# A change to a kernel

A Trainium2 kernel in Tile for eight cores. Each change is traced through the code before it is run; then its result is given, and at the end why.

## The inputs

From the reference program:

~~~python
kernel_name = 'mk_metaformer_d1_conv_nhwc384_47ad5f'
~~~

The reference program's inputs, by name, type and shape, before any split over the cores:

~~~text
x: bfloat16 [4, 32, 32, 384]
L0_conv_w_q: bfloat16 [384, 384]
L0_conv_b_q: bfloat16 [384]
L0_conv_w_off0: bfloat16 [3, 3, 64, 384]
L0_conv_b_off0: bfloat16 [384]
L0_conv_ln_g: bfloat16 [384]
L0_conv_ln_b: bfloat16 [384]
L0_conv_w_offp: bfloat16 [64, 2]
L0_conv_w_k: bfloat16 [384, 384]
L0_conv_b_k: bfloat16 [384]
L0_conv_w_v: bfloat16 [384, 384]
L0_conv_b_v: bfloat16 [384]
L0_conv_w_out: bfloat16 [384, 384]
L0_conv_b_out: bfloat16 [384]
L0_conv_rpe: bfloat16 [63, 63, 6]
L0_ffn_gate_w: bfloat16 [384, 4]
L0_ffn_gate_b: bfloat16 [4]
L0_ffn_w1: bfloat16 [4, 384, 1536]
L0_ffn_b1: bfloat16 [4, 1536]
L0_ffn_w2: bfloat16 [4, 1536, 384]
L0_ffn_b2: bfloat16 [4, 384]
~~~

## The kernel

This version passes the check below. Lines that stand in the diff are not repeated here, as marked.

~~~python
import numpy as np
import concourse.bass as bass
from concourse import mybir
from concourse.libnrt import PhysicalAddress, get_dma_mask_from_physical, logical_to_physical_core_id
BF = mybir.dt.bfloat16
F32 = mybir.dt.float32
HF = mybir.dt.float16
I32 = mybir.dt.int32
AF = mybir.ActivationFunctionType
OP = mybir.AluOpType
AX = mybir.AxisListType
PSUM = bass.MemoryType.PSUM
NKX, NU, WW = 64, 96, 34
HSTRIDE = NKX * NU * WW
GROWS = 33 * 32
def input_shard_spec():
    return {
        "x": (("core_a", "core_b"), None, None, None),
        "L0_conv_w_k": (None, "hbm"),
        "L0_conv_w_v": (None, "hbm"),
        "L0_conv_b_k": ("hbm",),
        "L0_conv_b_v": ("hbm",),
        "L0_conv_rpe": (None, None, "hbm"),
    }
def _consts():
    p = np.arange(128)
    c = np.zeros((2, 128, 96), np.float32)
    gb = np.broadcast_to((np.arange(6) * GROWS + 32) * 128.0, (128, 4, 6))
    hb = np.broadcast_to(np.arange(3) * float(HSTRIDE), (128, 4, 3))
    for hh in range(2):
        ref = np.zeros((128, 4, 6, 2), np.float32)
        for t in range(4):
            ref[:, t, :, 0] = (p % 32)[:, None]
            ref[:, t, :, 1] = (16 * hh + 4 * t + p // 32)[:, None]
        c[hh] = np.concatenate([ref.reshape(128, 48), gb.reshape(128, 24), hb.reshape(128, 12), np.zeros((128, 12))], 1)
    return c
def _upsample():
    a = np.zeros((25, 98), np.float32)
    for v in range(98):
        u = v - 46
        if u > 0:
# ... lines 42 to 47 stand in the diff
        ps = cc.remote_sem_update_broadcast(passed).ins
        for arm in tc.SwitchCoreId([mybir.EngineType.Pool], n=512):
            lg = arm.logical % 128
            me = logical_to_physical_core_id(lg, arm.node_id_4, trn_type="TRN2")
            sib = logical_to_physical_core_id(lg ^ 1, arm.node_id_4, trn_type="TRN2")
            mask = get_dma_mask_from_physical(me, sib)
            pa = PhysicalAddress.from_phys(sib)
            n = 0
            for d, s in transfers:
                cc.remote_dma(d, s, remote_sem=arrived, pid=pa.pnc, routing_id=arm.pa.rid, dma_engine_mask=mask)
                n += bin(mask).count("1")
        cc.wait_inc(arrived, n, acquire=[d for d, _ in transfers])
        cc.wait_inc(passed, ps.remote_sem_inc(), acquire=[d for d, _ in transfers])
def kernel(tc, ins, outs):
    nc = tc.nc
    V, S, G, T = nc.vector, nc.scalar, nc.gpsimd, nc.tensor
    W = {k.replace("L0_conv_", "c_").replace("L0_ffn_", "f_"): v for k, v in ins.items()}
    x = W["x"]
    out = outs[0]
    pid = nc.partition_id()
    hh = pid % 2
# ... lines 69 to 76 stand in the diff
    es = contextlib.ExitStack()
    with es:
        cp = es.enter_context(tc.tile_pool(name="const", bufs=1))
        ps = es.enter_context(tc.tile_pool(name="psum", bufs=1, space=PSUM))
# ... lines 81 to 100 stand in the diff
                vb = cp.tile([128, 3], BF, name=nm + "_b")
                G.dma_start(out=vb[:], in_=W[nm].rearrange("(k p) -> p k", p=128))
# ... lines 103 to 117 stand in the diff
        for j in range(2):
            G.dma_start(out=woff[j * 64:j * 64 + 64, :], in_=W["c_w_offp"][:, :])
# ... lines 120 to 149 stand in the diff
        gj = ap_.tile([25, 288], HF, name="gj")
        V.tensor_copy(gj[:], gj_ps[0:25, 0:288])
        f2_ps = pM("f2_ps")
        for h in range(3):
            T.matmul(f2_ps[0:96, h * 98:(h + 1) * 98], gj[:, h * 96:(h + 1) * 96], ups[:, 0:98], start=True, stop=True)
        F2 = ap_.tile([96, 3, 98], HF, name="F2")
        V.tensor_copy(F2[:], f2_ps[0:96, 0:294].rearrange("p (h v) -> p h v", h=3))
        TBv = TB[:].rearrange("a b -> (a b)").rearrange("(h k u w) -> h u k w", h=3, k=64, u=96)
# ... lines 158 to 217 stand in the diff
            o_ps = pM("o_ps")
            for tap in range(9):
                ky, kx = tap // 3, tap % 3
                T.matmul(o_ps[:].rearrange("p (y x) -> p y x", y=16), wc[:, c, tap, :], qh[:, c, ky:ky + 16, kx:kx + 32], start=(tap == 0), stop=(tap == 8))
            S.activation(o_sb[:, c, :], o_ps[:], AF.Identity, bias=vecs["c_b_off0"][:, c:c + 1])
            V.tensor_scalar(o_h[:, c, :], o_ps[:], vecs["c_b_off0"][:, c:c + 1], None, op0=OP.add)
        mu_ps = pM("mu_ps")
        for c in range(3):
            T.matmul(mu_ps[:], ones[:], o_h[:, c, :], start=(c == 0), stop=(c == 2))
        d_sb = ap_.tile([128, 3, 512], F32, name="d_sb", tag="qp")
        d2 = ap_.tile([128, 3, 512], HF, name="d2")
        for c in range(3):
            V.scalar_tensor_tensor(out=d_sb[:, c, :], in0=mu_ps[:], scalar=-1.0 / 384, in1=o_sb[:, c, :], op0=OP.mult, op1=OP.add)
            S.activation(d2[:, c, :], d_sb[:, c, :], AF.Square, scale=0.0625)
        var_ps = pM("var_ps")
        for c in range(3):
            T.matmul(var_ps[:], ones[:], d2[:, c, :], start=(c == 0), stop=(c == 2))
# ... lines 235 to 253 stand in the diff
        with tc.issue_after(tanh.ins):
            S.preload_act_table_set("natural_log_exp_and_others")
        V.scalar_tensor_tensor(out=pos[:], in0=th[:], scalar=16.0, in1=cst[:, 0:48], op0=OP.mult, op1=OP.add)
        def floor_clip(fl, src, n, lo, hi):
            ii = wp.tile([128, n], I32, name="ff_i")
            V.tensor_copy(ii[:], src)
            V.tensor_copy(fl, ii[:])
            gt = wp.tile([128, n], F32, name="ff_g")
            V.tensor_tensor(gt[:], fl, src, op=OP.is_gt)
            V.tensor_tensor(fl, fl, gt[:], op=OP.subtract)
            V.tensor_scalar(fl, fl, lo, hi, op0=OP.max, op1=OP.min)
        qc = ap_.tile([128, 48], F32, name="qc")
        V.tensor_scalar(qc[:], pos[:], -0.5, -1.0, op0=OP.add, op1=OP.max)
        V.tensor_scalar(qc[:], qc[:], 32.0, None, op0=OP.min)
        fl = ap_.tile([128, 48], F32, name="fl")
        floor_clip(fl[:], qc[:], 48, 0.0, 30.0)
        fl3 = fl[:].rearrange("p (a t) -> p a t", t=2)
        ixf = ap_.tile([128, 24], F32, name="ixf")
        V.scalar_tensor_tensor(out=ixf[:], in0=fl3[:, :, 1], scalar=32.0 * 128, in1=cst[:, 48:72], op0=OP.mult, op1=OP.add)
        V.scalar_tensor_tensor(out=ixf[:], in0=fl3[:, :, 0], scalar=128.0, in1=ixf[:], op0=OP.mult, op1=OP.add)
        ix = ap_.tile([128, 24], I32, name="ix")
        V.tensor_copy(ix[:], ixf[:])
        tw = ap_.tile([128, 2, 48], F32, name="tw")
        u = ap_.tile([128, 48], F32, name="u")
        V.tensor_tensor(u[:], qc[:], fl[:], op=OP.subtract)
        for i in range(2):
            ui = wp.tile([128, 48], F32, name="ui")
            vi = wp.tile([128, 48], F32, name="vi")
            V.tensor_scalar(ui[:], u[:], 1.0 - i, None, op0=OP.add)
            V.tensor_scalar(vi[:], u[:], -1.0, 1.0 + i, op0=OP.mult, op1=OP.add)
            V.tensor_tensor(ui[:], ui[:], vi[:], op=OP.min)
            V.tensor_scalar(tw[:, i, :], ui[:], 0.0, None, op0=OP.max)
        tw4 = tw[:].rearrange("p i (a t) -> p i a t", t=2)
        cw = ap_.tile([128, 4, 24], F32, name="cw")
        for i in range(4):
            V.tensor_tensor(cw[:, i, :], tw4[:, i // 2, :, 0], tw4[:, i % 2, :, 1], op=OP.mult)
        def windows(half, pp):
            sc = ap_.tile([128, 4, 3, 2], F32, name=f"sc{half}")
            V.tensor_copy(sc[:], pp[:].rearrange("p (t j s) -> p t j s", t=4, j=6)[:, :, bass.ds(hh * 3, 3), :])
            V.tensor_scalar(sc[:], sc[:], -1.0, 47.0, op0=OP.mult, op1=OP.add)
            V.tensor_scalar(sc[:], sc[:], 0.0, 63.0, op0=OP.max, op1=OP.min)
            scf = sc[:].rearrange("p t h s -> p (t h s)")
            f2 = ap_.tile([128, 24], F32, name=f"f2{half}")
            floor_clip(f2[:], scf, 24, 0.0, 63.0)
            r2 = ap_.tile([128, 24], F32, name=f"r2{half}")
            V.tensor_tensor(r2[:], scf, f2[:], op=OP.subtract)
            f23 = f2[:].rearrange("p (a s) -> p a s", s=2)
            bf = ap_.tile([128, 12], F32, name=f"bf{half}")
            V.scalar_tensor_tensor(out=bf[:], in0=f23[:, :, 0], scalar=float(NU * WW), in1=cst[:, 72:84], op0=OP.mult, op1=OP.add)
            V.scalar_tensor_tensor(out=bf[:], in0=f23[:, :, 1], scalar=float(WW), in1=bf[:], op0=OP.mult, op1=OP.add)
            bi = ap_.tile([128, 12], I32, name=f"bi{half}")
            V.tensor_copy(bi[:], bf[:])
            m2 = ap_.tile([128, 24], F32, name=f"m2{half}")
# ... lines 307 to 324 stand in the diff
        nc.sync.dma_start(out=xo[:], in_=x[0].rearrange("y x c -> (y x) c")[bass.ds(hh * 512, 512), :].rearrange("(t p) c -> p t c", p=128))
        wo = []
        for nm, r0, n in (("wo0", own, 128), ("wo1", own + 128, 64), ("wo2", oth, 128), ("wo3", oth + 128, 64)):
            t = cp.tile([n, 384], BF, name=nm)
            nc.sync.dma_start(out=t[:], in_=W["c_w_out"][bass.ds(r0, n), :])
            wo.append(t)
# ... lines 331 to 356 stand in the diff
                T.matmul(kv_ps[0:64, 128:256], wkv[:, k, 0, 128:192], xx[:, k, t * 128:(t + 1) * 128], start=(k == 0), stop=(k == 2))
            for k in range(3):
                T.matmul(kv_ps[:, 256:448], xx[:, k, t * 128:(t + 1) * 128], wkv[:, k, 1, :], start=(k == 0), stop=(k == 2))
            S.activation(kT0[:, tt * 128:(tt + 1) * 128], kv_ps[:, 0:128], AF.Identity, bias=bq8[:, 1, 0:1], scale=0.125)
# ... lines 361 to 367 stand in the diff
            for j in range(6):
                G.indirect_dma_start(out=gt_[:, j, :, :].rearrange("p k c -> p (k c)"), out_offset=None, in_=D[:, :],
                                     in_offset=bass.IndirectOffsetOnAxis(ap=ix[:, t * 6 + j:t * 6 + j + 1], axis=1))
            a0 = wp.tile([128, 6, 64], F32, name="a0", tag="a0")
            a1 = wp.tile([128, 6, 64], F32, name="a1", tag="a1")
            xs = wp.tile([128, 6, 64], HF, name="xs")
            wv = [cw[:, i, t * 6:t * 6 + 6].unsqueeze(2).broadcast_to([128, 6, 64]) for i in range(4)]
            V.tensor_tensor(a0[:], gt_[:, :, 0, :], wv[0], op=OP.mult)
# ... lines 376 to 382 stand in the diff
        acc = [ap_.tile([128, 1024], F32, name=f"acc{h}", tag=("xt", "xnT", "wc")[h]) for h in range(3)]
        def unit(half, h, t, wn, O):
            bi, m2, r2 = wn
            kt = kT0[64 * h:64 * h + 64, :] if h < 2 else kT1[:, :]
            qv = qo0[64 * h:64 * h + 64, :] if h < 2 else qo1[:, :]
            tt = half * 4 + t
            col = t * 3 + h
            win = wp.tile([128, 33, 34], HF, name="win", bufs=6)
            G.indirect_dma_start(out=win[:].rearrange("p y x -> p (y x)"), out_offset=None, in_=TB[:, :],
                                 in_offset=bass.IndirectOffsetOnAxis(ap=bi[:, col:col + 1], axis=1))
            L0 = wp.tile([128, 33, 32], HF, name="L0", bufs=2)
            L = wp.tile([128, 33, 32], HF, name="L", bufs=3)
            S.activation(L0[:], win[:, :, 0:32], AF.Copy, scale=m2[:, 2 * col:2 * col + 1])
            V.scalar_tensor_tensor(out=L[:], in0=win[:, :, 1:33], scalar=r2[:, 2 * col:2 * col + 1], in1=L0[:], op0=OP.mult, op1=OP.add)
            dg = wp.tile([128, 2, 128], HF, name="dg", bufs=3)
            V.tensor_scalar(dg[:, 0, :], idb[:], m2[:, 2 * col + 1:2 * col + 2], None, op0=OP.mult)
            V.tensor_scalar(dg[:, 1, :], idb[:], r2[:, 2 * col + 1:2 * col + 2], None, op0=OP.mult)
            Sp = pS("Sp")
            for i in range(3):
                for mh in range(2):
                    dst = Sp[:, mh * 512:(mh + 1) * 512]
                    if i == 0:
                        T.matmul(dst, kt[:, tt * 128:(tt + 1) * 128], qv[:, mh * 512:(mh + 1) * 512], start=True, stop=False)
                    else:
                        T.matmul(dst.rearrange("p (y x) -> p y x", y=16), dg[:, i - 1, :], L[:, 16 * mh + i - 1:16 * mh + i + 15, :], start=False, stop=(i == 2))
            P = wp.tile([128, 1024], BF, name="P", bufs=3)
# ... lines 409 to 473 stand in the diff
        sc = cp.tile([128, 4, 4], F32, name="gsc")
        V.tensor_tensor(sc[:], g_ps[:, 0:16].rearrange("p (t e) -> p t e", t=4), gbb[:].unsqueeze(1).broadcast_to([128, 4, 4]), op=OP.add)
        mx = cp.tile([128, 4], F32, name="gmx")
        V.tensor_reduce(mx[:], sc[:], axis=AX.X, op=OP.max)
# ... lines 478 to 484 stand in the diff
        pr = cp.tile([128, 4, 4], F32, name="gpr")
        V.tensor_tensor(pr[:], ex[:], sm[:].unsqueeze(2).broadcast_to([128, 4, 4]), op=OP.mult)
        rk = cp.tile([128, 4, 4], F32, name="grk")
        V.memset(rk[:], 0.0)
        cm = cp.tile([128, 4], F32, name="gcm")
        for e in range(4):
            for f in range(4):
                if f != e:
                    V.tensor_tensor(cm[:], pr[:, :, f], pr[:, :, e], op=OP.is_ge if f < e else OP.is_gt)
                    V.tensor_tensor(rk[:, :, e], rk[:, :, e], cm[:], op=OP.add)
        mk = cp.tile([128, 4, 4], F32, name="gmk")
        V.tensor_scalar(mk[:], rk[:], 1.5, None, op0=OP.is_lt)
        V.tensor_tensor(mk[:], mk[:], pr[:], op=OP.mult)
        V.tensor_reduce(sm[:], mk[:], axis=AX.X, op=OP.add)
        V.tensor_scalar(sm[:], sm[:], 1e-9, None, op0=OP.add)
        V.reciprocal(sm[:], sm[:])
# ... lines 501 to 507 stand in the diff
            b_ps = pM("b_ps")
            T.matmul(b_ps[:, 0:384], mT[:, t * 128:(t + 1) * 128], b2[:], start=True, stop=True)
            V.tensor_tensor(tt_[:, t, :], tt_[:, t, :], b_ps[:, 0:384], op=OP.add)
        obs = [fp.tile([128, 384], BF, name=f"ob{t}") for t in range(4)]
# ... lines 512 to 522 stand in the diff
                    T.matmul(y_ps[:, 0:384], hT[:, m, t * 128:(t + 1) * 128], w2[e][:, m, :], start=(m == 0), stop=(m == 11))
                V.scalar_tensor_tensor(out=obs[t][:] if e == 3 else tt_[:, t, :], in0=y_ps[:, 0:384], scalar=mk[:, t, e:e + 1], in1=tt_[:, t, :], op0=OP.mult, op1=OP.add)
# ... lines 525 to 531 stand in the diff
~~~

## The check

Each version is built for the chip and then run in the instruction-level simulator with its race detector on. The run must end, and the outputs must be finite and agree with the reference within bounds. A version can fail by a data race, a semaphore race, a deadlock, NaN or inf, wrong values, a read of memory that it has not written, or a refusal by the build. The simulator fills memory that was never written with NaN and refuses most reads of bytes that still belong to an earlier tile. Tile gives a tile its slot at its first write; tiles of one tag take their slots in the order in which the code first writes them, while other ready work may be reordered; a deadlock over slots is found when the kernel is built.

## Change 1, to the kernel above

~~~diff
--- before.py
+++ after.py
@@ -42,6 +42,11 @@
             for i in range(25):
                 a[i, v] = max(0.0, 1.0 - abs(u / 2.0 - (i + 1)))
     return a
+def _consts2():
+    c = np.zeros((128, 226), np.float32)
+    c[:, :128] = np.eye(128)
+    c[:25, 128:] = _upsample()
+    return c
 def pair_exchange(tc, nc, transfers):
     with tc.collective(replica_groups=[list(range(8))], shared_outs=[d for d, _ in transfers], sems=2) as cc:
         arrived, passed = cc.sems
@@ -69,8 +74,7 @@
     own = hh * 192
     oth = 192 - hh * 192
     cst_d = nc.inline_tensor(_consts(), name="cst_tab")
-    ups_d = nc.inline_tensor(_upsample(), name="ups_tab")
-    idn_d = nc.inline_tensor(np.eye(128, dtype=np.float32), name="idn_tab")
+    cin_d = nc.inline_tensor(_consts2(), name="cin_tab")
     D = nc.dram_tensor("samp_tab", [6 * GROWS // 2, 256], HF)
     TB = nc.dram_tensor("bias_tab", [3 * HSTRIDE // 1088, 1088], HF)
     import contextlib
@@ -81,20 +85,29 @@
         def pS(name="pS"):
             return ps.tile([128, 1024], F32, name=name, tag="S", bufs=2)
         def pO(name="pO"):
-            return ps.tile([128, 1024], F32, name=name, tag="O", bufs=1)
+            return ps.tile([128, 1024], F32, name=name, tag="O", bufs=2)
         def pM(name="pM"):
-            return ps.tile([128, 512], F32, name=name, tag="M", bufs=2)
+            return pO(name)[:, 0:512]
         fa = es.enter_context(contextlib.ExitStack())
         ap_ = fa.enter_context(tc.tile_pool(name="front", bufs=1))
         wp = fa.enter_context(tc.tile_pool(name="work", bufs=2))
+        cin = cp.tile([128, 226], F32, name="cin")
+        S.dma_start(out=cin[:], in_=cin_d[:])
+        S.preload_act_table_set("natural_log_exp_and_others")
         xt = ap_.tile([128, 8, 384], BF, name="xt")
         xg = x[0].rearrange("y x c -> (y x) c").rearrange("(t p) c -> p t c", p=128)
         for i in range(4):
             nc.sync.dma_start(out=xt[:, 2 * i:2 * i + 2, :], in_=xg[:, 2 * i:2 * i + 2, :])
-        idf = cp.tile([128, 128], F32, name="idf")
-        G.dma_start(out=idf[:], in_=idn_d[:])
         wq = ap_.tile([128, 3, 384], BF, name="wq")
         nc.sync.dma_start(out=wq[:], in_=W["c_w_q"].rearrange("(k p) c -> p k c", p=128))
+        wc = ap_.tile([128, 3, 9, 128], BF, name="wc")
+        G.memset(wc[:], 0.0)
+        qp = ap_.tile([128, 3, 34, 34], HF, name="qp")
+        G.memset(qp[:, :, 0:34:33, :], 0.0)
+        G.memset(qp[:, :, 1:33, 0:34:33], 0.0)
+        for j in range(6):
+            nc.sync.dma_start(out=wc[(j % 2) * 64:(j % 2) * 64 + 64, j // 2, :, (j % 2) * 64:(j % 2) * 64 + 64],
+                              in_=W["c_w_off0"][:, :, :, j * 64:j * 64 + 64].rearrange("a b i o -> i (a b) o"))
         vecs = {}
         with nc.allow_non_contiguous_dma(reason="small vectors"):
             for nm in ("c_b_q", "c_b_off0", "c_ln_g", "c_ln_b"):
@@ -103,15 +116,8 @@
                 vf = cp.tile([128, 3], F32, name=nm + "_f")
                 G.tensor_copy(vf[:], vb[:])
                 vecs[nm] = vf
-        wc = ap_.tile([128, 3, 9, 128], BF, name="wc")
-        V.memset(wc[:], 0.0)
-        for j in range(6):
-            nc.sync.dma_start(out=wc[(j % 2) * 64:(j % 2) * 64 + 64, j // 2, :, (j % 2) * 64:(j % 2) * 64 + 64],
-                              in_=W["c_w_off0"][:, :, :, j * 64:j * 64 + 64].rearrange("a b i o -> i (a b) o"))
         cst = ap_.tile([128, 96], F32, name="cst")
         G.dma_start(out=cst[:], in_=cst_d[bass.ds(hh, 1), :, :].rearrange("o p c -> (o p) c"))
-        ups32 = ap_.tile([25, 98], F32, name="ups32")
-        G.dma_start(out=ups32[:], in_=ups_d[:])
         rp = ap_.tile([25, 25, 3], BF, name="rp")
         G.dma_start(out=rp[:], in_=W["c_rpe"][0:25, 0:25, :])
         woff = ap_.tile([128, 2], BF, name="woff")
@@ -120,30 +126,83 @@
         wqo = ap_.tile([128, 3, 192], BF, name="wqo")
         G.dma_start(out=wqo[:], in_=W["c_w_q"][:, bass.ds(own, 192)].rearrange("(k p) c -> p k c", p=128))
         bb = ap_.tile([128, 2, 2], BF, name="bb")
-        V.memset(bb[:], 0.0)
+        G.memset(bb[:], 0.0)
         for i, (src, o) in enumerate(((W["c_b_q"], own), (W["c_b_k"], 0))):
             G.dma_start(out=bb[:, i, 0:1], in_=src[bass.ds(o, 128)].rearrange("(p o) -> p o", o=1))
             G.dma_start(out=bb[0:64, i, 1:2], in_=src[bass.ds(o + 128, 64)].rearrange("(p o) -> p o", o=1))
-        wkv = ap_.tile([128, 3, 2, 192], BF, name="wkv")
-        for i, nm in enumerate(("c_w_k", "c_w_v")):
-            nc.sync.dma_start(out=wkv[:, :, i, :], in_=W[nm].rearrange("(k p) c -> p k c", p=128))
-        idb = cp.tile([128, 128], HF, name="idb")
-        V.tensor_copy(idb[:], idf[:])
-        ups = ap_.tile([25, 98], BF, name="ups")
-        V.tensor_copy(ups[:], ups32[:])
-        ones = cp.tile([128, 128], BF, name="ones")
-        V.memset(ones[:], 1.0)
-        epsv = cp.tile([128, 3], F32, name="epsv")
-        for i, e in enumerate((1e-6, 1e-3, 1e-5)):
-            V.memset(epsv[:, i:i + 1], e)
-        wo12 = ap_.tile([128, 3, 12], BF, name="wo12")
+        wo12 = ap_.tile([128, 3, 12], F32, name="wo12")
         G.memset(wo12[:], 0.0)
         for j in range(6):
             G.tensor_copy(wo12[(j % 2) * 64:(j % 2) * 64 + 64, j // 2, 2 * j:2 * j + 2], woff[(j % 2) * 64:(j % 2) * 64 + 64, :])
         bq8 = ap_.tile([128, 2, 2], F32, name="bq8")
         G.tensor_copy(bq8[:, 0, :], bb[:, 0, :])
         G.tensor_scalar(bq8[:, 1, :], bb[:, 1, :], 0.125, None, op0=OP.mult)
-        S.preload_act_table_set("natural_log_exp_and_others")
+        va = ap_.tile([128, 8, 3, 128], HF, name="va")
+        G.memset(va[:, :, :, 64:128], 1.0)
+        at_snd = cp.tile([128, 2, 512], HF, name="at_snd")
+        G.memset(at_snd[64:128, 1, :], 0.0)
+        e_t = cp.tile([128, 16], F32, name="e_t")
+        G.memset(e_t[:], 2.718281828459045)
+        ones = cp.tile([128, 128], BF, name="ones")
+        V.memset(ones[:], 1.0)
+        epsv = cp.tile([128, 3], F32, name="epsv")
+        for i, e in enumerate((1e-6, 1e-3, 1e-5)):
+            V.memset(epsv[:, i:i + 1], e)
+        idf = cin[:, 0:128]
+        idb = cp.tile([128, 128], HF, name="idb")
+        V.tensor_copy(idb[:], idf)
+        xn = ap_.tile([128, 8, 384], HF, name="xn")
+        xnT = ap_.tile([128, 3, 1024], HF, name="xnT")
+        def ln_stats(tiles, ei, tag):
+            n = len(tiles)
+            mv = cp.tile([128, n, 2], F32, name=tag + "mv")
+            for i, t in enumerate(tiles):
+                st = cp.tile([128, 6], F32, name=f"{tag}st{i}")
+                V.bn_stats(st[:], t)
+                V.bn_aggr(mv[:, i, :], st[:])
+            rs = cp.tile([128, n], F32, name=tag + "rs")
+            S.activation(rs[:], mv[:, :, 1], AF.Ln, bias=epsv[:, ei:ei + 1])
+            S.activation(rs[:], rs[:], AF.Exp, scale=-0.5)
+            nm = cp.tile([128, n], F32, name=tag + "nm")
+            V.scalar_tensor_tensor(out=nm[:], in0=mv[:, :, 0], scalar=-1.0, in1=rs[:], op0=OP.mult, op1=OP.mult)
+            return mv, rs, nm
+        Dv = D[:].rearrange("a b -> (a b)").rearrange("(g r d c) -> g r d c", g=6, d=2, c=64)
+        for half in range(2):
+            tiles = range(4 * half, 4 * half + 4)
+            mv, rs, nm = ln_stats([xt[:, t, :] for t in tiles], 0, f"lnc{half}")
+            for i, t in enumerate(tiles):
+                if t % 2:
+                    S.activation(xn[:, t, :], xt[:, t, :], AF.Identity, scale=rs[:, i:i + 1], bias=nm[:, i:i + 1])
+                else:
+                    V.tensor_scalar(xn[:, t, :], xt[:, t, :], mv[:, i, 0:1], rs[:, i:i + 1], op0=OP.subtract, op1=OP.mult)
+                if t % 2:
+                    for i2 in (t - 1, t):
+                        for dy in range(2):
+                            r0 = i2 * 128 + 32 * (1 - dy)
+                            nc.sync.dma_start(out=Dv[:, r0:r0 + 128, dy, :].rearrange("g p c -> p g c"), in_=xn[:, i2, :].rearrange("p (g c) -> p g c", g=6))
+            for k in range(3):
+                tp = ps.tile([128, 1024], HF, name="tp", tag="O", bufs=2)
+                for i, t in enumerate(tiles):
+                    T.transpose(tp[:, i * 128:(i + 1) * 128], xn[:, t, k * 128:(k + 1) * 128], idb[:])
+                if k % 2:
+                    V.tensor_copy(xnT[:, k, half * 512:(half + 1) * 512], tp[:, 0:512])
+                else:
+                    S.copy(xnT[:, k, half * 512:(half + 1) * 512], tp[:, 0:512])
+        qh = ap_.tile([128, 3, 18, 34], HF, name="qh")
+        for c in range(3):
+            q_ps = pS("q_ps")
+            for half in range(2):
+                for k in range(3):
+                    T.matmul(q_ps[:, half * 512:(half + 1) * 512], wq[:, k, c * 128:(c + 1) * 128], xnT[:, k, half * 512:(half + 1) * 512], start=(k == 0), stop=(k == 2))
+                dst = qp[:, c, 1 + 16 * half:17 + 16 * half, 1:33]
+                src = q_ps[:, half * 512:(half + 1) * 512].rearrange("p (y x) -> p y x", y=16)
+                if half:
+                    V.tensor_scalar(dst, src, vecs["c_b_q"][:, c:c + 1], None, op0=OP.add)
+                else:
+                    S.activation(dst, src, AF.Identity, bias=vecs["c_b_q"][:, c:c + 1])
+            V.tensor_copy(qh[:, c, :, :], qp[:, c, bass.ds(hh * 16, 18), :])
+        ups = ap_.tile([25, 98], BF, name="ups")
+        V.tensor_copy(ups[:], cin[0:25, 128:226])
         gj_ps = pM("gj_ps")
         for h in range(3):
             T.matmul(gj_ps[0:25, h * 96:(h + 1) * 96], rp[:, :, h], ups[:, 0:96], start=True, stop=True)
@@ -158,60 +217,8 @@
         def hankel(h):
             a = F2[:, h, :]
             return bass.AP(a.tensor, a.offset, [list(a.ap[0]), [1, 64], [1, 34]])
-        xn = ap_.tile([128, 8, 384], HF, name="xn")
-        xnT = ap_.tile([128, 3, 1024], HF, name="xnT")
-        def ln_stats(src, tiles, ei, tag):
-            n = len(tiles)
-            mv = cp.tile([128, n, 2], F32, name=tag + "mv")
-            for i, t in enumerate(tiles):
-                st = wp.tile([128, 6], F32, name=tag + "st")
-                V.bn_stats(st[:], src[:, t, :])
-                V.bn_aggr(mv[:, i, :], st[:])
-            rs = cp.tile([128, n], F32, name=tag + "rs")
-            S.activation(rs[:], mv[:, :, 1], AF.Ln, bias=epsv[:, ei:ei + 1])
-            S.activation(rs[:], rs[:], AF.Exp, scale=-0.5)
-            nm = cp.tile([128, n], F32, name=tag + "nm")
-            V.scalar_tensor_tensor(out=nm[:], in0=mv[:, :, 0], scalar=-1.0, in1=rs[:], op0=OP.mult, op1=OP.mult)
-            return mv, rs, nm
-        Dv = D[:].rearrange("a b -> (a b)").rearrange("(g r d c) -> g r d c", g=6, d=2, c=64)
-        for half in range(2):
-            tiles = range(4 * half, 4 * half + 4)
-            mv, rs, nm = ln_stats(xt, tiles, 0, f"lnc{half}")
-            for i, t in enumerate(tiles):
-                if t % 2:
-                    S.activation(xn[:, t, :], xt[:, t, :], AF.Identity, scale=rs[:, i:i + 1], bias=nm[:, i:i + 1])
-                else:
-                    V.tensor_scalar(xn[:, t, :], xt[:, t, :], mv[:, i, 0:1], rs[:, i:i + 1], op0=OP.subtract, op1=OP.mult)
-                if t % 2:
-                    for i2 in (t - 1, t):
-                        for dy in range(2):
-                            r0 = i2 * 128 + 32 * (1 - dy)
-                            nc.sync.dma_start(out=Dv[:, r0:r0 + 128, dy, :].rearrange("g p c -> p g c"), in_=xn[:, i2, :].rearrange("p (g c) -> p g c", g=6))
-            for k in range(3):
-                tp = ps.tile([128, 1024], HF, name="tp", tag="M", bufs=2)
-                for i, t in enumerate(tiles):
-                    T.transpose(tp[:, i * 128:(i + 1) * 128], xn[:, t, k * 128:(k + 1) * 128], idb[:])
-                if k % 2:
-                    V.tensor_copy(xnT[:, k, half * 512:(half + 1) * 512], tp[:, 0:512])
-                else:
-                    S.copy(xnT[:, k, half * 512:(half + 1) * 512], tp[:, 0:512])
         for h in range(3):
             nc.sync.dma_start(out=TBv[h], in_=hankel(h))
-        qp = ap_.tile([128, 3, 34, 34], HF, name="qp")
-        V.memset(qp[:], 0.0)
-        qh = ap_.tile([128, 3, 18, 34], HF, name="qh")
-        for c in range(3):
-            q_ps = pS("q_ps")
-            for half in range(2):
-                for k in range(3):
-                    T.matmul(q_ps[:, half * 512:(half + 1) * 512], wq[:, k, c * 128:(c + 1) * 128], xnT[:, k, half * 512:(half + 1) * 512], start=(k == 0), stop=(k == 2))
-                dst = qp[:, c, 1 + 16 * half:17 + 16 * half, 1:33]
-                src = q_ps[:, half * 512:(half + 1) * 512].rearrange("p (y x) -> p y x", y=16)
-                if half:
-                    V.tensor_scalar(dst, src, vecs["c_b_q"][:, c:c + 1], None, op0=OP.add)
-                else:
-                    S.activation(dst, src, AF.Identity, bias=vecs["c_b_q"][:, c:c + 1])
-            V.tensor_copy(qh[:, c, :, :], qp[:, c, bass.ds(hh * 16, 18), :])
         o_sb = ap_.tile([128, 3, 512], F32, name="o_sb")
         o_h = ap_.tile([128, 3, 512], HF, name="o_h")
         for c in range(3):
@@ -235,19 +242,15 @@
         rstd = ap_.tile([128, 512], F32, name="rstd")
         S.activation(rstd[:], var_ps[:], AF.Ln, scale=256.0 / 384, bias=epsv[:, 1:2])
         S.activation(rstd[:], rstd[:], AF.Exp, scale=-0.5)
-        ge = ap_.tile([128, 3, 512], HF, name="ge")
-        gl = ap_.tile([128, 3, 512], HF, name="gl")
+        gf = ap_.tile([128, 3, 512], F32, name="gf")
         for c in range(3):
             z = wp.tile([128, 512], F32, name="z", tag="a0")
             V.tensor_tensor(z[:], d_sb[:, c, :], rstd[:], op=OP.mult)
-            gf = wp.tile([128, 512], F32, name="gf", tag="a1")
-            S.activation(gf[:], z[:], AF.Gelu, scale=vecs["c_ln_g"][:, c:c + 1], bias=vecs["c_ln_b"][:, c:c + 1])
-            G.tensor_copy(ge[:, c, :], gf[:])
-            V.tensor_tensor(gl[:, c, :], gf[:], ge[:, c, :], op=OP.subtract)
+            S.activation(gf[:, c, :], z[:], AF.Gelu, scale=vecs["c_ln_g"][:, c:c + 1], bias=vecs["c_ln_b"][:, c:c + 1])
         off_ps = pM("off_ps")
         for t in range(4):
-            for i in range(6):
-                T.matmul(off_ps[:, t * 12:(t + 1) * 12], (ge if i < 3 else gl)[:, i % 3, t * 128:(t + 1) * 128], wo12[:, i % 3, :], start=(i == 0), stop=(i == 5))
+            for i in range(3):
+                T.matmul(off_ps[:, t * 12:(t + 1) * 12], gf[:, i, t * 128:(t + 1) * 128], wo12[:, i, :], start=(i == 0), stop=(i == 2))
         pos = ap_.tile([128, 48], F32, name="pos")
         th = ap_.tile([128, 48], F32, name="th")
         tanh = S.activation(th[:], off_ps[:, 0:48], AF.Tanh)
@@ -307,18 +310,22 @@
             V.tensor_scalar(m2[:], r2[:], -1.0, 1.0, op0=OP.mult, op1=OP.add)
             return bi, m2, r2
         win_a = windows(0, pos)
-        qo0 = ap_.tile([128, 1024], HF, name="qo0", tag="d2")
+        qo0 = ap_.tile([128, 1024], HF, name="qo0")
         qo1 = ap_.tile([64, 1024], HF, name="qo1", tag="wq")
         for lo, n, dst, bc in ((0, 128, qo0, 0), (128, 64, qo1, 1)):
             q_ps = pS("qo_ps")
             for k in range(3):
                 for half in range(2):
                     T.matmul(q_ps[0:n, half * 512:(half + 1) * 512], wqo[:, k, lo:lo + n], xnT[:, k, half * 512:(half + 1) * 512], start=(k == 0), stop=(k == 2))
-            S.activation(dst[:], q_ps[0:n, :], AF.Identity, bias=bq8[0:n, 0, bc:bc + 1])
+            with tc.issue_after(tanh.ins):
+                S.activation(dst[:], q_ps[0:n, :], AF.Identity, bias=bq8[0:n, 0, bc:bc + 1])
+        wkv = ap_.tile([128, 3, 2, 192], BF, name="wkv")
+        for i, nm in enumerate(("c_w_k", "c_w_v")):
+            nc.sync.dma_start(out=wkv[:, :, i, :], in_=W[nm].rearrange("(k p) c -> p k c", p=128))
         bvb = cp.tile([128, 192], BF, name="bvb")
         nc.sync.dma_start(out=bvb[:], in_=W["c_b_v"].rearrange("(o c) -> o c", o=1).broadcast_to([128, 192]))
-        bob = cp.tile([128, 384], BF, name="bob")
-        nc.sync.dma_start(out=bob[:], in_=W["c_b_out"].rearrange("(o c) -> o c", o=1).broadcast_to([128, 384]))
+        bo = cp.tile([1, 384], BF, name="bo")
+        nc.sync.dma_start(out=bo[:], in_=W["c_b_out"].rearrange("(o c) -> o c", o=1))
         gbb = cp.tile([128, 4], BF, name="gbb")
         nc.sync.dma_start(out=gbb[:], in_=W["f_gate_b"].rearrange("(o c) -> o c", o=1).broadcast_to([128, 4]))
         xo = cp.tile([128, 4, 384], BF, name="xo")
@@ -331,26 +338,27 @@
         gwb = cp.tile([128, 3, 4], BF, name="gwb")
         nc.sync.dma_start(out=gwb[:], in_=W["f_gate_w"].rearrange("(k p) e -> p k e", p=128))
         gw = cp.tile([128, 3, 4], F32, name="gw")
-        G.tensor_copy(gw[:], gwb[:])
-        b1b = cp.tile([128, 4, 12], BF, name="b1b")
-        with nc.allow_non_contiguous_dma(reason="small"):
-            nc.sync.dma_start(out=b1b[:], in_=W["f_b1"].rearrange("e (k p) -> p e k", p=128))
+        b1b = cp.tile([48, 128], BF, name="b1b")
+        nc.sync.dma_start(out=b1b[:], in_=W["f_b1"].rearrange("e (k p) -> (e k) p", p=128))
+        b1h = cp.tile([48, 128], HF, name="b1h")
         b1 = cp.tile([128, 4, 12], F32, name="b1")
-        G.tensor_copy(b1[:], b1b[:])
         b2 = cp.tile([4, 384], BF, name="b2")
         nc.sync.dma_start(out=b2[:], in_=W["f_b2"][:, :])
-        w1 = [cp.tile([128, 3, 1536], BF, name=f"w1_{e}") for e in range(4)]
-        w2 = [cp.tile([128, 12, 384], BF, name=f"w2_{e}") for e in range(4)]
-        for e in range(4):
-            nc.sync.dma_start(out=w1[e][:], in_=W["f_w1"][e].rearrange("(k p) h -> p k h", p=128))
-        for e in range(4):
-            nc.sync.dma_start(out=w2[e][:], in_=W["f_w2"][e].rearrange("(k p) d -> p k d", p=128))
+        w1, w2 = [None] * 4, [None] * 4
+        for e in range(2):
+            w1[e] = cp.tile([128, 3, 1536], BF, name=f"w1_{e}")
+            w2[e] = cp.tile([128, 12, 384], BF, name=f"w2_{e}")
+        def load_w(e, i, after=None):
+            w = (w1, w2)[i][e]
+            if after is not None:
+                V.tensor_copy(w[0:1, 0, 0:1], after)
+            src = W["f_w1"][e].rearrange("(k p) h -> p k h", p=128) if i == 0 else W["f_w2"][e].rearrange("(k p) d -> p k d", p=128)
+            nc.sync.dma_start(out=w[:], in_=src)
+        load_w(0, 0)
         kT0 = ap_.tile([128, 1024], HF, name="kT0", tag="o_h")
         kT1 = ap_.tile([64, 1024], HF, name="kT1", tag="rstd")
-        va = ap_.tile([128, 8, 3, 128], HF, name="va", tag="xn")
-        V.memset(va[:, :, :, 64:128], 1.0)
         def keys_values(xx, t, tt):
-            kv_ps = pM("kv_ps")
+            kv_ps = pS("kv_ps")
             for k in range(3):
                 T.matmul(kv_ps[:, 0:128], wkv[:, k, 0, 0:128], xx[:, k, t * 128:(t + 1) * 128], start=(k == 0), stop=(k == 2))
             for k in range(3):
@@ -361,7 +369,7 @@
             S.activation(kT1[:, tt * 128:(tt + 1) * 128], kv_ps[0:64, 128:256], AF.Identity, bias=bq8[0:64, 1, 1:2], scale=0.125)
             V.tensor_tensor(va[:, tt, :, 0:64], kv_ps[:, 256:448].rearrange("p (h c) -> p h c", h=3), bvb[:].rearrange("p (h c) -> p h c", h=3), op=OP.add)
         xsT = ap_.tile([128, 3, 512], HF, name="xsT", tag="o_sb")
-        xsP = ap_.tile([128, 3, 512], HF, name="xsP", tag="ge")
+        xsP = ap_.tile([128, 3, 512], HF, name="xsP")
         posP = ap_.tile([128, 48], F32, name="posP")
         def sample(t):
             gt_ = wp.tile([128, 6, 4, 64], HF, name="gath", bufs=2)
@@ -376,7 +384,7 @@
             for i in range(1, 4):
                 V.tensor_tensor(a1[:], gt_[:, :, i, :], wv[i], op=OP.mult)
                 V.tensor_tensor((xs if i == 3 else a0)[:], a0[:], a1[:], op=OP.add)
-            tp = ps.tile([128, 1024], HF, name="tp", tag="M", bufs=2)
+            tp = ps.tile([128, 1024], HF, name="tp", tag="S", bufs=2)
             for k in range(3):
                 T.transpose(tp[:, k * 128:(k + 1) * 128], xs[:].rearrange("p g c -> p (g c)")[:, k * 128:(k + 1) * 128], idb[:])
             S.copy(xsT[:, :, t * 128:(t + 1) * 128], tp[:, 0:384].rearrange("p (k n) -> p k n", k=3))
@@ -409,65 +417,93 @@
             S.activation(P[:], Sp[:], AF.Exp)
             for mh in range(2):
                 T.matmul(O[:, mh * 512:(mh + 1) * 512], va[:, tt, h, :], P[:, mh * 512:(mh + 1) * 512], start=(t == 0), stop=(t == 3))
-        O = pO()
+        O0, O1 = pO("O0"), pO("O1")
         for t in range(4):
             sample(t)
             keys_values(xsT, t, t)
-            unit(0, 0, t, win_a, O)
-        V.tensor_copy(acc[0][:], O[:])
+            unit(0, 0, t, win_a, O0)
+            unit(0, 1, t, win_a, O1)
         pair_exchange(tc, nc, [(xsP[:].rearrange("p k n -> p (k n)"), xsT[:].rearrange("p k n -> p (k n)")), (posP[:], pos[:])])
-        for h in (1, 2):
-            O = pO()
-            for t in range(4):
-                unit(0, h, t, win_a, O)
-            V.tensor_copy(acc[h][:], O[:])
+        V.tensor_copy(acc[0][:], O0[:])
+        V.tensor_copy(acc[1][:], O1[:])
+        O = pO()
+        for t in range(4):
+            unit(0, 2, t, win_a, O)
+        V.tensor_copy(acc[2][:], O[:])
         win_b = windows(1, posP)
         for t in range(4):
             keys_values(xsP, t, 4 + t)
+        G.tensor_copy(gw[:], gwb[:])
+        G.tensor_copy(b1h[:], b1b[:])
+        b1_ps = ps.tile([128, 1024], HF, name="b1_ps", tag="S", bufs=2)
+        T.transpose(b1_ps[:, 0:48], b1h[:], idb[0:48, 0:48])
+        V.tensor_copy(b1[:].rearrange("p e k -> p (e k)"), b1_ps[:, 0:48])
+        fin = [[ap_.tile([128, 512], F32, name=f"fin{h}{i}", tag=f"fin{i}", bufs=2) for i in range(2)] for h in range(3)]
         for h in range(3):
             O = pO()
             for t in range(4):
                 unit(1, h, t, win_b, O)
-            V.tensor_tensor(acc[h][:], acc[h][:], O[:], op=OP.add)
+                if (h, t) in ((0, 1), (1, 1), (2, 0)):
+                    load_w(*{0: (0, 1), 1: (1, 0), 2: (1, 1)}[h], after=va[0:1, 4 + t, 0, 0:1])
+            for i in range(2):
+                mo = 512 - hh * 512 if i == 0 else hh * 512
+                V.tensor_tensor(fin[h][i][:], acc[h][:, bass.ds(mo, 512)], O[:, bass.ds(mo, 512)], op=OP.add)
         at_own = cp.tile([128, 2, 512], HF, name="at_own")
-        at_snd = cp.tile([128, 2, 512], HF, name="at_snd")
         at_rcv = cp.tile([128, 2, 512], HF, name="at_rcv")
-        G.memset(at_snd[64:128, 1, :], 0.0)
         for h in range(3):
-            rc = wp.tile([64, 1024], F32, name="rc", tag="gath", bufs=2)
-            S.activation(rc[:], acc[h][64:128, :], AF.Ln)
-            S.activation(rc[:], rc[:], AF.Exp, scale=-1.0)
             p0, k = (64 * h, 0) if h < 2 else (0, 1)
-            V.tensor_tensor(at_own[p0:p0 + 64, k, :], acc[h][0:64, bass.ds(hh * 512, 512)], rc[:, bass.ds(hh * 512, 512)], op=OP.mult)
-            V.tensor_tensor(at_snd[p0:p0 + 64, k, :], acc[h][0:64, bass.ds(512 - hh * 512, 512)], rc[:, bass.ds(512 - hh * 512, 512)], op=OP.mult)
+            for i, dst in enumerate((at_snd, at_own)):
+                rc = wp.tile([64, 512], F32, name="rc", tag="gath", bufs=2)
+                S.activation(rc[:], fin[h][i][64:128, :], AF.Ln)
+                S.activation(rc[:], rc[:], AF.Exp, scale=-1.0)
+                V.tensor_tensor(dst[p0:p0 + 64, k, :], fin[h][i][0:64, :], rc[:], op=OP.mult)
         pair_exchange(tc, nc, [(at_rcv[:].rearrange("p k n -> p (k n)"), at_snd[:].rearrange("p k n -> p (k n)"))])
         fa.close()
         fp = es.enter_context(tc.tile_pool(name="ffn", bufs=1))
         wp = es.enter_context(tc.tile_pool(name="work2", bufs=2))
         tt_ = fp.tile([128, 4, 384], F32, name="tt_")
-        xb = fp.tile([128, 4, 384], F32, name="xb")
-        for t in range(4):
-            V.tensor_tensor(xb[:, t, :], xo[:, t, :], bob[:], op=OP.add)
-        for t in range(4):
-            y_ps = pM("y_ps")
+        for e in (2, 3):
+            w1[e] = fp.tile([128, 3, 1536], BF, name=f"w1_{e}")
+            w2[e] = fp.tile([128, 12, 384], BF, name=f"w2_{e}")
+        Y2 = [pS("y01"), pS("y23")]
+        Y = [Y2[t // 2][:, (t % 2) * 512:(t % 2) * 512 + 384] for t in range(4)]
+        for t in range(4):
             sl = slice(t * 128, (t + 1) * 128)
-            parts = ((at_own[:, 0, sl], wo[0]), (at_own[0:64, 1, sl], wo[1]), (at_rcv[:, 0, sl], wo[2]), (at_rcv[0:64, 1, sl], wo[3]))
-            for i, (l, r) in enumerate(parts):
-                T.matmul(y_ps[:, 0:384], l, r[:], start=(i == 0), stop=(i == 3))
-            V.tensor_tensor(tt_[:, t, :], xb[:, t, :], y_ps[:, 0:384], op=OP.add)
+            T.matmul(Y[t], idb[:], xo[:, t, :], start=True, stop=False)
+            T.matmul(Y[t], ones[0:1, :], bo[:], start=False, stop=False)
+            T.matmul(Y[t], at_own[:, 0, sl], wo[0][:], start=False, stop=False)
+            T.matmul(Y[t], at_own[0:64, 1, sl], wo[1][:], start=False, stop=False)
+        for t in range(4):
+            sl = slice(t * 128, (t + 1) * 128)
+            T.matmul(Y[t], at_rcv[:, 0, sl], wo[2][:], start=False, stop=False)
+            T.matmul(Y[t], at_rcv[0:64, 1, sl], wo[3][:], start=False, stop=True)
         tn = fp.tile([128, 4, 384], F32, name="tn")
-        mv, rs, nm = ln_stats(tt_, range(4), 2, "lnt")
-        for t in range(4):
-            V.tensor_scalar(tn[:, t, :], tt_[:, t, :], mv[:, t, 0:1], rs[:, t:t + 1], op0=OP.subtract, op1=OP.mult)
         tnT = fp.tile([128, 3, 512], F32, name="tnT")
         tnb = fp.tile([128, 3, 512], HF, name="tnb")
-        for k in range(3):
-            tp = pM("tpf")
-            for t in range(4):
-                T.transpose(tp[:, t * 128:(t + 1) * 128], tn[:, t, k * 128:(k + 1) * 128], idf[:])
-            S.copy(tnb[:, k, :], tp[:])
-            V.tensor_copy(tnT[:, k, :], tp[:])
-        g_ps = pM("g_ps")
+        tp01, tp2 = pO("tp01"), pO("tp2")
+        for pr_ in range(2):
+            mv, rs, nm = ln_stats([Y[2 * pr_], Y[2 * pr_ + 1]], 2, f"lnt{pr_}")
+            for i in range(2):
+                t = 2 * pr_ + i
+                if i:
+                    S.activation(tn[:, t, :], Y[t], AF.Identity, scale=rs[:, i:i + 1], bias=nm[:, i:i + 1])
+                else:
+                    V.tensor_scalar(tn[:, t, :], Y[t], mv[:, i, 0:1], rs[:, i:i + 1], op0=OP.subtract, op1=OP.mult)
+                for k in range(3):
+                    o = (tp01, tp01, tp2)[k][:, (k % 2) * 512 + t * 128:(k % 2) * 512 + (t + 1) * 128]
+                    T.transpose(o, tn[:, t, k * 128:(k + 1) * 128], idf)
+            hs = slice(pr_ * 256, (pr_ + 1) * 256)
+            v01 = tp01[:].rearrange("p (k n) -> p k n", k=2)[:, :, hs]
+            S.copy(tnb[:, 0:2, hs], v01)
+            S.copy(tnb[:, 2, hs], tp2[:, hs])
+            V.tensor_copy(tnT[:, 0:2, hs], v01)
+            V.tensor_copy(tnT[:, 2, hs], tp2[:, hs])
+            for t in (2 * pr_, 2 * pr_ + 1):
+                V.tensor_copy(tt_[:, t, :], Y[t])
+        for e in (2, 3):
+            for i in range(2):
+                load_w(e, i, after=tt_[0:1, 0, 0:1])
+        g_ps = tp2[:, 512:1024]
         for t in range(4):
             for k in range(3):
                 T.matmul(g_ps[:, t * 4:(t + 1) * 4], tnT[:, k, t * 128:(t + 1) * 128], gw[:, k, :], start=(k == 0), stop=(k == 2))
@@ -478,7 +514,7 @@
         mxb = mx[:].unsqueeze(2).broadcast_to([128, 4, 4])
         ex = cp.tile([128, 4, 4], F32, name="gex")
         V.tensor_tensor(ex[:], sc[:], mxb, op=OP.subtract)
-        S.activation(ex[:], ex[:], AF.Exp)
+        G.tensor_tensor(ex[:].rearrange("p t e -> p (t e)"), e_t[:], ex[:].rearrange("p t e -> p (t e)"), op=OP.pow)
         sm = cp.tile([128, 4], F32, name="gsm")
         V.tensor_reduce(sm[:], ex[:], axis=AX.X, op=OP.add)
         V.reciprocal(sm[:], sm[:])
@@ -501,7 +537,7 @@
         V.tensor_tensor(mk[:], mk[:], sm[:].unsqueeze(2).broadcast_to([128, 4, 4]), op=OP.mult)
         mT_ps = pM("mT_ps")
         for t in range(4):
-            T.transpose(mT_ps[0:4, t * 128:(t + 1) * 128], mk[:, t, :], idf[:])
+            T.transpose(mT_ps[0:4, t * 128:(t + 1) * 128], mk[:, t, :], idf)
         mT = cp.tile([4, 512], BF, name="mT")
         V.tensor_copy(mT[:], mT_ps[0:4, :])
         for t in range(4):
@@ -512,11 +548,14 @@
         every = [fp.tile([128, 8, 384], BF, name=f"every{t}") for t in range(4)]
         for e in range(4):
             hT = wp.tile([128, 12, 512], BF, name="hT")
-            for m in range(12):
+            for m2 in range(6):
                 h_ps = pS("h_ps")
-                for k in range(3):
-                    T.matmul(h_ps[:, 0:512], w1[e][:, k, m * 128:(m + 1) * 128], tnb[:, k, :], start=(k == 0), stop=(k == 2))
-                S.activation(hT[:, m, :], h_ps[:, 0:512], AF.Gelu, bias=b1[:, e, m:m + 1])
+                for i in range(2):
+                    m = 2 * m2 + i
+                    hv = h_ps[:, i * 512:(i + 1) * 512]
+                    for k in range(3):
+                        T.matmul(hv, w1[e][:, k, m * 128:(m + 1) * 128], tnb[:, k, :], start=(k == 0), stop=(k == 2))
+                    S.activation(hT[:, m, :], hv, AF.Gelu, bias=b1[:, e, m:m + 1])
             for t in range(4):
                 y_ps = pM("y2_ps")
                 for m in range(12):
@@ -525,7 +564,22 @@
         ov = out[:].rearrange("b y x c -> (b y x) c").rearrange("(r t p) c -> t p r c", r=8, p=128)
         with tc.collective(replica_groups=[list(range(8))], shared_outs=[e[:] for e in every], sems=4) as cc:
             for t in range(4):
-                cc.remote_dma_broadcast_einops(every[t][:], obs[t][:], remote_sem=cc.sems[t], repeat="R p f -> S p R f")
-            for t in range(4):
-                cc.wait_inc(cc.sems[t], 16, acquire=[every[t][:]])
-                nc.sync.dma_start(out=ov[t], in_=every[t][:])
+                G.tensor_copy(every[t][:, 0, :], obs[t][:])
+                for arm in tc.SwitchCoreId([mybir.EngineType.Pool], n=512):
+                    lg = arm.logical % 128
+                    r = lg % 8
+                    me = logical_to_physical_core_id(lg, arm.node_id_4, trn_type="TRN2")
+                    dst = logical_to_physical_core_id(lg - r, arm.node_id_4, trn_type="TRN2")
+                    if r:
+                        cc.remote_dma(every[t][:, r, :], obs[t][:], remote_sem=cc.sems[t], pid=PhysicalAddress.from_phys(dst).pnc,
+                                      routing_id=arm.pa.rid, dma_engine_mask=get_dma_mask_from_physical(me, dst))
+                    else:
+                        if t == 0:
+                            cc.wait_entry_barrier(synchronizes=[every[0][:]])
+                        n = 0
+                        for q in range(1, 8):
+                            src = logical_to_physical_core_id(lg + q, arm.node_id_4, trn_type="TRN2")
+                            n += bin(get_dma_mask_from_physical(src, me)).count("1")
+                        cc.wait_inc(cc.sems[t], n, acquire=[every[t][:]])
+        for t in range(4):
+            nc.sync.dma_start(out=ov[t], in_=every[t][:])
~~~

### Trace

1. Hunks in order.
- `_consts2` and `cin_d` merge the identity and upsample tables into `cin` [128,226]; `idf` becomes `cin[:, 0:128]`.
- PSUM: tag "O" gets 2 buffers, and `pM` becomes half of a `pO` tile; tag "M" is gone.
- `wc`, `qp`, `va`, `at_snd`, `bb` are cleared on GpSimd; `qp` only at its border.
- LayerNorm, transposes and the q projection move earlier; `ln_stats` takes a list.
- `ge`/`gl` become fp32 `gf`, with `wo12` fp32.
- `qo0`, `va`, `xsP` lose shared tags; the `qo` activations are placed after `tanh`; `wkv` loads later.
- `bob` becomes `bo` [1,384]; `b1` comes by a transpose; weights load through `load_w`.
- `kv_ps` and the sample `tp` go to tag "S"; heads 0 and 1 interleave in `O0`, `O1`.
- `fin` tiles (tags `fin0`, `fin1`, 2 buffers each); normalisation is per half.
- Output projection accumulates in `Y`; gate exp becomes a GpSimd `pow`; `h_ps` holds two m.
- The last broadcast becomes a gather to r = 0; the stores stand outside the collective.

2. PSUM space. A [128,1024] F32 tile is 4096 bytes, two banks. "S" takes 2 × 2 = 4 banks and "O" 2 × 2 = 4, together 8. The HF `tp` tiles are 2048 bytes and fit in a slot. The total is exactly the 8 banks that the Trainium skill gives in its PSUM page.

3. Do the tables arrive before use? `S.dma_start(out=cin[:], in_=cin_d[:])` writes all 226 columns; `idb` copies 0:128 and `ups` copies `cin[0:25, 128:226]`, 98 columns. Closed.

4. Is `qp` read anywhere unwritten? Rows 0 and 33 are cleared over all columns, columns 0 and 33 over rows 1 to 32. The interior is written by half 0 (rows 1–16) and half 1 (rows 17–32), columns 1–32. `qp[:, c, bass.ds(hh * 16, 18), :]` reads rows 0–17 or 16–33. Every byte has a writer.

5. Offset product. `gf` and `wo12` are both F32, three terms with `start=(i == 0)`, `stop=(i == 2)`. Groups t = 0 to 3 use columns 0–11 to 36–47 of one bank. Each `start` clears the bits of the bank, but the earlier group has ended by then and its data stay. Closed.

6. "S" and "O" order in the first phase. `O0` and `O1` hold both "O" slots. Each trip writes, in "S", the sample `tp`, `kv_ps`, the head-0 `Sp` and the head-1 `Sp`; each is freed by its own reader, and none needs an "O" slot. The third `O` waits for an "O" slot, which `V.tensor_copy(acc[0][:], O0[:])` frees after the last head-0 unit. No cycle.

7. `fin` slots. Tags `fin0` and `fin1` hold two tiles for three heads. Could `fin[2][0]` deadlock, since readers of `fin[0][0]` are printed after its write? The add for h = 2 waits for a slot. The Ln, Exp and multiply on `fin[0][0]` need only `fin[0][0]`, a `gath` slot and `at_snd`; none waits on `fin[2]`. Other ready work may go first, so that reader runs and frees the slot. The `rc` tiles come in code order and those of h = 0 and 1 need no h = 2 value. Closed by that reordering.

8. `load_w`. `V.tensor_copy(w[0:1, 0, 0:1], after)` writes one element, then the DMA overwrites the whole tile; the write-after-write order is Tile's. The calls cover (0,0), (0,1), (1,0), (1,1) and, after `tt_`, (2,·) and (3,·): eight, all of them read. SBUF in the constant pool shrinks by two experts, 2 × 18432 bytes.

9. `b1`. `b1h` [48,128] is transposed against `idb[0:48, 0:48]`, HF to an HF tile, 48 columns, unit step and even count. The order (e k) matches `b1` flattened. Closed.

10. `Y`. t = 0 to 3 each own one bank (two tiles, offsets 0 and 512). The first matmul has `start=True`, the later ones accumulate, and the last has `stop=True` after `at_rcv`. `idb` times `xo` gives the residual; `ones[0:1, :]` times `bo` gives the bias. `bn_stats` reads 384 columns. Both S slots are freed by `V.tensor_copy(tt_[:, t, :], Y[t])` before `h_ps` needs one.

11. `tp01`, `tp2`, `g_ps`. `tp2` uses columns 0–511 for k = 2, and `g_ps` is its second bank. `mT_ps` takes the slot of `tp01` after the copies, and `b_ps` that of `tp2` after `sc`. No cycle. The `pow` has SBUF operands on GpSimd: `e_t` [128,16], and `ex` flattened to the same shape. The Trainium skill does not say whether `pow` is supported there; the result equals exp.

12. Last collective, on r = 0. `G.tensor_copy(every[t][:, 0, :], obs[t][:])` writes row 0. Cores r = 1 to 7 send `obs[t][:]` into `every[t][:, r, :]` on `lg - r`. The count n sums the mask bits for q = 1 to 7, one per engine as in `pair_exchange`. Each t has its own semaphore. After `cc.wait_inc(cc.sems[t], n, acquire=[every[t][:]])` all eight rows are present. Closed for core 0.

13. The same code on r = 1. Row 0 of its own `every[t]` is written by the GpSimd copy. Its `cc.remote_dma` names row 1, but the bytes go to the core found from `lg - r`, which is core 0. No core sends to core 1: `dst` is always the r = 0 core. The old `remote_dma_broadcast_einops` filled every core's `every`; nothing replaces that. So on core 1, rows 1 to 7 of `every[t]`, 7 × 768 = 5376 bytes per partition, have no writer.

14. Are those rows read? `for t in range(4): nc.sync.dma_start(out=ov[t], in_=every[t][:])` stands outside the `SwitchCoreId` arms and so runs on all eight cores over all rows. On cores 1 to 7 it reads 5376 unwritten bytes per partition for each t. `every` lies in the pool opened after `fa.close()`, so its bytes may be those of front or work tiles, or never written. In either case the read is one the check objects to. No printed line clears these rows.

15. Could it be harmless? If only core 0's `out` were compared and a plain DMA of NaN fill were tolerated, the values would be right. Which cores are compared is not in the printed lines, and the check counts an unwritten read as a fault by itself.

16. Weighing. The slot, bank and weight-load changes close. The remaining fault is certain on every schedule: the stores on cores 1 to 7 read rows of `every` that no instruction writes on those cores. The forecast is a refused read of unwritten or stale bytes at the first such store; the main doubt is whether the simulator looks at those cores' stores.

Verdict before the run: it reads memory that it has not written, or goes out of bounds (chance of passing: 42 in 100).

### Result

The version read memory that it had not written, or went out of bounds.

~~~text
concourse.bass_interp.WorkerFailure: Worker process crashed during simulation: 2 (exit code 1), 3 (exit code 1), 6 (exit code 1)
Worker 2 raised RuntimeError: Attempt to read data for sbuf tensor every0_3118 (id: 302) accessed memory that's potentially conflicting with
- gf_393 (line 245, id: 57)
(The other workers' errors are in this exception's `raised`, and on stderr.)
~~~

## Trying a fix

Steps 13 and 14 found it: workers 2, 3 and 6 crashed; worker 2 names its read of `every0_3118` (id 302), whose unwritten rows overlap `gf_393` (line 245, id 57). All cores store all rows, so every core needs the peers' rows; the gather lines are the fault.

~~~diff
--- before.py
+++ after.py
@@ -565,21 +565,7 @@
         with tc.collective(replica_groups=[list(range(8))], shared_outs=[e[:] for e in every], sems=4) as cc:
             for t in range(4):
-                G.tensor_copy(every[t][:, 0, :], obs[t][:])
-                for arm in tc.SwitchCoreId([mybir.EngineType.Pool], n=512):
-                    lg = arm.logical % 128
-                    r = lg % 8
-                    me = logical_to_physical_core_id(lg, arm.node_id_4, trn_type="TRN2")
-                    dst = logical_to_physical_core_id(lg - r, arm.node_id_4, trn_type="TRN2")
-                    if r:
-                        cc.remote_dma(every[t][:, r, :], obs[t][:], remote_sem=cc.sems[t], pid=PhysicalAddress.from_phys(dst).pnc,
-                                      routing_id=arm.pa.rid, dma_engine_mask=get_dma_mask_from_physical(me, dst))
-                    else:
-                        if t == 0:
-                            cc.wait_entry_barrier(synchronizes=[every[0][:]])
-                        n = 0
-                        for q in range(1, 8):
-                            src = logical_to_physical_core_id(lg + q, arm.node_id_4, trn_type="TRN2")
-                            n += bin(get_dma_mask_from_physical(src, me)).count("1")
-                        cc.wait_inc(cc.sems[t], n, acquire=[every[t][:]])
+                cc.remote_dma_broadcast_einops(every[t][:], obs[t][:], remote_sem=cc.sems[t], repeat="R p f -> S p R f")
+            for t in range(4):
+                cc.wait_inc(cc.sems[t], 16, acquire=[every[t][:]])
         for t in range(4):
             nc.sync.dma_start(out=ov[t], in_=every[t][:])
~~~

Each of eight senders adds 2 to every receiver's `cc.sems[t]`, 16 in all, and fills its row there, so the stores after the collective read eight written rows on every core. The buffers and four semaphores stay, and no space is added. What remains is a second fault that the crash hid, such as the `pow` on GpSimd, the `Y` accumulation or the exchanges giving wrong values or a race; the build already went through. Chance of passing: 77 in 100.

The patched version passed the check.

The run confirms that filling `every` on all cores cures the fault; it was not run on a chip. The patch gives up the gather to the `r == 0` core and its per-arm counts. "every core needs the peers' rows" goes too far: a defined read needs only some local writer, and which cores' `out` is compared is not printed. The stores are another place to mend, if only core 0's `out` counts. No run tested the other hunks alone.

## Why change 1 failed

The rule is that most reads by a core may take only bytes that something has written for the tile read; it comes from the check's statement and the message. The earlier kernel was protected by `remote_dma_broadcast_einops`, which filled every receiver's `every` before the stores.

On a chip the stores on cores 1 to 7 would put leftover bytes in their `out`. Whether that `out` is used is not printed, so harm there is unclear.

The trace in hindsight. Steps 13 and 14 decided it, and 7 × 768 = 5376 holds. Step 14's "may be those of front or work tiles, or never written" is settled, for the conflict that worker 2 reports, as a front tile. The doubt in step 16, whether those cores' stores are examined, is settled: they are. Step 15's question, which cores are compared, stays open, since the patched version fills the rows on all cores. The patched version no longer has the gather's count in step 12.

Step 8's count holds: each expert has w1, 3 × 1536 × 2 = 9216, and w2, 12 × 384 × 2 = 9216, so 18432 bytes per partition, and the tiles of two experts move from the constant pool to `fp`. Step 1 is wrong in one detail: `va` is not cleared, its columns 64 to 127 are set to 1.0; nothing later in the trace rests on that.

To carry over. When a broadcast into every core's buffer becomes a gather to one core, check each read of that buffer outside the per-core arms: on the cores that receive nothing, every row read needs a local writer.
